# A change to a kernel

A Trainium2 kernel in raw Bass. Each change is traced through the code before it is run; then its result is given, and at the end why.

## The inputs

From the reference program:

~~~python
kernel_name = 'mk_hybrid_d1_jaxref_r8_a42d21'
~~~

The reference program's inputs, by name, type and shape:

~~~text
L0_attn_a_u: float32 [16, 256, 128]
L0_attn_a_W_in: float32 [548, 128]
L0_attn_a_conv_w: float32 [288, 1, 4]
L0_attn_a_conv_b: float32 [288]
L0_attn_a_dt_bias: float32 [4]
L0_attn_a_A_log: float32 [4]
L0_attn_a_D: float32 [4]
L0_attn_a_norm_w: float32 [256]
L0_attn_a_W_out: float32 [128, 256]
L0_attn_b_Win: float32 [512, 128]
L0_attn_b_A_log: float32 [256, 16]
L0_attn_b_WB: float32 [16, 128]
L0_attn_b_WC: float32 [16, 128]
L0_attn_b_Wdt: float32 [256, 128]
L0_attn_b_bdt: float32 [256]
L0_attn_b_dt_bias: float32 [256]
L0_attn_b_gamma: float32 [256]
L0_attn_b_beta: float32 [256]
L0_attn_b_Wout: float32 [128, 256]
L0_ffn_wqkv: float32 [2, 128, 1536]
L0_ffn_q_scale: float32 [2, 64]
L0_ffn_k_scale: float32 [2, 64]
L0_ffn_wo: float32 [2, 512, 128]
L0_ffn_ln_g: float32 [2, 128]
L0_ffn_ln_b: float32 [2, 128]
L0_ffn_w1: float32 [2, 128, 682]
L0_ffn_b1: float32 [2, 682]
L0_ffn_w2: float32 [2, 341, 128]
L0_ffn_b2: float32 [2, 128]
~~~

## The kernel

This version passes the check below. Parts that the changes do not touch are left out, as marked.

~~~python
import numpy as np
import concourse.bass as bass
from concourse import mybir
from contextlib import ExitStack
D, SEQ, BATCH = 128, 256, 16
NT = 2 * SEQ
PAIRS = BATCH // 2
NTOK = BATCH * SEQ
HEADS, DH, WINDOW, DEPTH = 8, 64, 64, 2
INNER = HEADS * DH
HID = 341
HID_TILES = [(0, 128), (128, 128), (256, HID - 256)]
DI = 256
NS = 16
# ... lines 15 to 23 left out
def layout(sizes):
    at, out = 0, {}
# ... lines 26 to 29 left out
FIRST, N_FIRST = layout([
# ... lines 31 to 35 left out
REST, N_REST = layout(
# ... lines 37 to 40 left out
BF, N_BF = layout([("ident16", 128), ("band", 384), ("causal", 384), ("sel", 32 * 128)])
def program(nc, x_in, first_in, rest_in, bf_in, out):
# ... lines 43 to 45 left out
    with ctx:
        def sb(name, shape, dt=f32):
            return ctx.enter_context(nc.sbuf_tensor(name, shape, dt))
        def sem(name):
            return ctx.enter_context(nc.semaphore(name))
        X = sb("X", [128, NTOK])
# ... lines 52 to 54 left out
        def F(name, a=0, b=None, p=128):
            at, n = FIRST[name]
            return first[0:p, at + a:at + (n if b is None else b)]
        def W(name, a=0, b=None, p0=0, p=128):
            at, n = REST[name]
            return rest[p0:p, at + a:at + (n if b is None else b)]
        def T16(name, a=0, b=None, p=128):
            at, n = BF[name]
            return tabs16[0:p, at + a:at + (n if b is None else b)]
        ARENA = 24832
        arena = sb("arena", [128, ARENA])
        used = {}
        def shared(phase, shape):
            at = used.get(phase, 0)
            n = int(np.prod(shape[1:]))
            used[phase] = at + n
            assert used[phase] <= ARENA
            a = arena[0:shape[0], at:at + n]
            if len(shape) == 3:
                a = a.rearrange("p (a b) -> p a b", a=shape[1])
            if len(shape) == 4:
                a = a.rearrange("p (a b c) -> p a b c", a=shape[1], b=shape[2])
            return a
        psum = ctx.enter_context(nc.psum_tensor("psum", [128, 8, 512], f32))
        bank = [psum[:, k, :] for k in range(8)]
        STAT = bank[7]
        XC = sb("XC", [128, NT])
# ... lines 82 to 87 stand in the diff
        ln_mean = sem("ln_mean")
        ln_cen = sem("ln_cen")
        ln_sq = sem("ln_sq")
        ln_var = sem("ln_var")
        ln_log = sem("ln_log")
        ln_rs = sem("ln_rs")
        ln_out = sem("ln_out")
        def ln_pe(pe, n, src):
            pe.wait_ge(ln_in, n + 1)
            nc.tensor.matmul(STAT, F("mean128"), src, start=True, stop=True).then_inc(ln_mean, 1)
            pe.wait_ge(ln_sq, n + 1)
            nc.tensor.matmul(STAT, F("mean128"), LSQ[:, :], start=True, stop=True).then_inc(ln_var, 1)
        def ln_act(act, n):
            act.wait_ge(ln_cen, n + 1)
            nc.scalar.activation(LSQ[:, :], CEN[:, :], ACT.Square).then_inc(ln_sq, 1)
            act.wait_ge(ln_var, n + 1)
            nc.scalar.activation(LLOG[:, :], STAT, ACT.Ln, bias=eps_col[:, :]).then_inc(ln_log, 1)
            act.wait_ge(ln_log, n + 1)
            nc.scalar.activation(LRS[:, :], LLOG[:, :], ACT.Exp, scale=-0.5).then_inc(ln_rs, 1)
        def ln_dve(dve, n, src, dst):
            dve.wait_ge(ln_mean, n + 1)
            nc.vector.tensor_tensor(CEN[:, :], src, STAT, ALU.subtract).then_inc(ln_cen, 1)
            dve.wait_ge(ln_rs, n + 1)
            dve.wait_ge(ln_cen, n + 1)
            nc.vector.tensor_tensor(dst, pair(CEN), pair(LRS), ALU.mult).then_inc(ln_out, 1)
        def pair(t):
            return t[:, :].rearrange("p (b t) -> p b t", b=2)
        eps_col = sb("eps_col", [128, 1])
        floor_col = sb("floor_col", [128, 1])
        unscale_col = sb("unscale_col", [128, 1])
        convW = sb("convW", [128, CONV, 288])
        a_exp = sb("a_exp", [128, 16])
        sg_bias = sb("sg_bias", [128, 2 * NS])
        th_bias = sb("th_bias", [128, 2 * NS])
        dt_bias_b = sb("dt_bias_b", [128, 2])
        out_bias_b = sb("out_bias_b", [128, 1])
        tab = sb("tab", [128, DEPTH, 2, 4, DH])
        b1f = sb("b1f", [128, DEPTH, 6])
        in_first = sem("in_first")
        in_x = sem("in_x")
        in_rest = sem("in_rest")
        pre_a = sem("pre_a")
        pre_aexp = sem("pre_aexp")
        pre_ps = sem("pre_ps")
        pre_fold = sem("pre_fold")
# ... lines 133 to 138 stand in the diff
        sp = sb("sp", [128, 10, 16])
        adt = sb("adt", [128, 16])
        AM = sb("AM", [128, 2, 3, 128])
# ... lines 142 to 149 stand in the diff
        a_sp = sem("a_sp")
        a_spd = sem("a_spd")
        a_adt1 = sem("a_adt1")
        a_adt = sem("a_adt")
        a_xtp = sem("a_xtp")
# ... lines 155 to 177 left out
        HN = sb("HN", [128, NT])
# ... lines 179 to 224 left out
        f_qkt = sem("f_qkt")
        f_vp = sem("f_vp")
        f_v = sem("f_v")
        class Norm:
            def __init__(self, tag):
# ... lines 230 to 259 stand in the diff
        m_wu = sem("m_wu")
        m_vb = sem("m_vb")
# ... lines 262 to 267 stand in the diff
        m_sq = sem("m_sq")
        m_var = sem("m_var")
        m_log = sem("m_log")
        m_rs = sem("m_rs")
        m_n = sem("m_n")
        m_out = sem("m_out")
        m_x = sem("m_x")
        out_done = sem("out_done")
        block = ctx.enter_context(nc.Block())
        LN_A, LN_M = 0, PAIRS
        class Slot:
            def __init__(self, eng, ph, i, j, last=None):
                self.eng, self.ph, self.i, self.j = eng, ph, i, j
                last = j if last is None else last
                self.looped = not isinstance(i, int)
                self.post = 1 <= j and last <= SLOTS
                self.pre = -1 <= j and last <= SLOTS - 2
                self.outer = last + 2 < PAIRS
                self.last = last
# ... lines 287 to 293 left out
            def tokens(self, m):
                at = (self.j + m) % PAIRS * NT
                return bass.ds(self.i * (2 * NT) + at, NT) if self.looped else slice(at, at + NT)
            def wait(self, semaphore, per, n, slot=0):
                self.count(semaphore, 2 * per, per * (SLOTS * self.ph + self.j + slot) + n)
            def wait_pair(self, semaphore, slot):
                self.count(semaphore, 2, PAIRS * self.ph + (self.j + slot) % PAIRS + 1)
            def count(self, semaphore, per_turn, const):
                if not self.looped:
                    if const > 0:
                        self.eng.wait_ge(semaphore, const)
                else:
                    assert const > 0
                    self.eng.wait_ge(semaphore, self.i * per_turn + const)
# ... lines 308 to 310 left out
        def passes(eng, ph, slot):
            for n in (-2, -1, 0, 1):
                slot(Slot(eng, ph, 0, n))
            with eng.Fori(0, 2) as i:
                for j in (2, 3):
                    slot(Slot(eng, ph, i, j, j + 2))
            for n in range(6, PAIRS + 1):
                slot(Slot(eng, ph, 0, n))
            with eng.Fori(0, PAIRS // 2 - 1) as i:
                for j in (PAIRS + 1, PAIRS + 2):
# ... lines 321 to 326 stand in the diff
        @block.sync
        def _(sp_):
            sp_.dma_start(first[:, :], first_in).then_inc(in_first, 16)
            sp_.dma_start(X[:, :], x_in).then_inc(in_x, 16)
            sp_.dma_start(tabs16[:, :], bf_in).then_inc(in_first, 16)
            sp_.dma_start(rest[:, :], rest_in).then_inc(in_rest, 16)
            with sp_.Fori(0, PAIRS) as i:
                sp_.wait_ge(f_x, i + (PAIRS + 1))
                sp_.dma_start(out[:, bass.ds(i * NT, NT)], X[:, bass.ds(i * NT, NT)]).then_inc(out_done, 16)
            sp_.wait_ge(out_done, 16 * PAIRS)
        @block.gpsimd
        def _(pool):
            pool.wait_ge(in_first, 32)
            with pool.Fori(0, PAIRS) as i:
                pool.wait_ge(a_adt, i + 1)
                for q in range(8):
# ... lines 343 to 348 left out
                    nc.gpsimd.tensor_tensor(AM[:, q % 2, 2, :], F("ones"), a[:, 1, :].to_broadcast([128, 128]),
                                            ALU.mult).then_inc(a_am, 1)
            def pool_slot(k):
                if k.outer:
                    if k.j > -2:
                        k.wait_pair(outer.cen, 1)
                    nc.gpsimd.tensor_copy(XC[:, :], X[:, k.tokens(2)]).then_inc(outer.ready, 1)
                if not k.pre:
                    return
                for n in range(8):
                    part = n % 2
                    k.wait(f_prod, 8, n + 1, slot=1)
                    nc.gpsimd.tensor_tensor(CQ[:, part, :], CQ[:, part, :], SQN[:, part, :], ALU.add).then_inc(f_rope, 1)
                    k.wait(f_rope, 8, n + 1, slot=1)
                    k.wait(f_sc, 8, n + 1, slot=1)
                    heads = CQ[:, part, :].rearrange("p (h d) -> p h d", d=DH)
                    nc.gpsimd.tensor_tensor(heads, heads, SC[:, part, :].unsqueeze(2).to_broadcast([128, HEADS, DH]),
                                            ALU.mult).then_inc(f_qk, 1)
            def layers_pool(ph):
# ... lines 368 to 383 stand in the diff
        def _(pe):
            mm = nc.tensor.matmul
            pe.wait_ge(in_first, 32)
            pe.wait_ge(pre_a, 1)
            with pe.Fori(0, PAIRS) as i:
                ln_pe(pe, i + LN_A, XC[:, :])
                pe.wait_ge(ln_out, i + (LN_A + 1))
                for tt in range(4):
                    b, t = divmod(tt, 2)
                    last = mm(bank[5][:, 4 * tt:4 * tt + 4], XN[:, b, 3 + 128 * t:131 + 128 * t],
                              F("a_win", 544, 548), start=True, stop=True)
                last.then_inc(a_dt, 1)
                for k in range(2):
                    for c in range(CONV):
                        last = mm(bank[2 + k][:, :], convW[:, c, 128 * k:128 * k + 128], XN[:, :, c:c + SEQ],
# ... lines 399 to 416 left out
                def segsum(q):
# ... lines 418 to 425 left out
                    mm(seg[:, 256:384], AM[:, q % 2, 1, :], F("le"), start=False, stop=True).then_inc(a_seg, 1)
# ... lines 427 to 509 left out
            def hidden(k, half, m, done):
                at, size = HID_TILES[m]
# ... lines 512 to 546 left out
            def project(k, n):
                tt, part = divmod(n, 2)
# ... lines 549 to 560 left out
            def to_features(k, n):
                part = n % 2
# ... lines 563 to 601 left out
                        flip(k, *k.unit(u))
                    pe_dense(k, 2 * u + 1)
                    if k.unit(u - 1):
                        weigh(k, *k.unit(u - 1))
# ... lines 606 to 649 stand in the diff
            A = nc.scalar.activation
            EXP_LN = "natural_log_exp_and_others"
            nc.scalar.preload_act_table_set(EXP_LN)
            act.wait_ge(in_first, 32)
            A(a_exp[:, :], F("a_alog"), ACT.Exp).then_inc(pre_aexp, 1)
            act.wait_ge(pre_a, 1)
            with act.Fori(0, PAIRS) as i:
                nc.scalar.preload_act_table_set(EXP_LN)
                ln_act(act, i + LN_A)
                act.wait_ge(a_spd, i * 2 + 1)
                A(sp[:, 1, :], sp[:, 0, :], ACT.Abs).then_inc(a_sp, 1)
                act.wait_ge(a_sp, i * 3 + 1)
                A(sp[:, 2, :], sp[:, 1, :], ACT.Exp, scale=-1.0).then_inc(a_sp, 1)
                act.wait_ge(a_spd, i * 2 + 2)
                A(sp[:, 4, :], sp[:, 3, :], ACT.Ln).then_inc(a_sp, 1)
                for k in range(2):
                    act.wait_ge(a_z, i * 6 + (k + 1))
                    A(XA[:, k, :], bank[2 + k][:, :], ACT.Silu, bias=F("a_convb", k, k + 1)).then_inc(a_act, 1)
                for k, (dst, src) in enumerate(((BA, bank[4]), (CA, bank[6]))):
                    act.wait_ge(a_z, i * 6 + (k + 3))
                    A(dst[:, :], src[0:NS, :], ACT.Silu, bias=F("a_convb_bc", k, k + 1, p=NS)).then_inc(a_act, 1)
                for k in range(2):
                    act.wait_ge(a_z, i * 6 + (k + 5))
                    A(ZS[:, k, :], bank[k][:, :], ACT.Silu).then_inc(a_act, 1)
                nc.scalar.preload_act_table_set(EXP_LN)
                for q in range(8):
# ... lines 676 to 678 left out
                    A(LM[:, q % 2, :], bank[q % 2][:, 0:384], ACT.Exp).then_inc(a_lm, 1)
                for k in range(2):
                    act.wait_ge(a_yg, i * 2 + (k + 1))
                    A(YS[:, k, :], Y[:, k, :], ACT.Square).then_inc(a_ysq, 1)
                act.wait_ge(a_ms, i + 1)
                A(LLOG[:, :], STAT, ACT.Ln, bias=eps_col[:, :]).then_inc(a_log, 1)
                act.wait_ge(a_log, i + 1)
                A(LRS[:, :], LLOG[:, :], ACT.Exp, scale=-0.5).then_inc(a_rs, 1)
# ... lines 687 to 712 left out
            def gelus(k):
                for m, (at, size) in enumerate(HID_TILES):
                    k.wait(f_g, 3, m + 1, slot=-1)
                    A(GE[0:size, m, :], HID_BANK[1][m][0:size, :], ACT.Gelu,
                      bias=b1f[0:size, k.layer(-1), 3 + m:4 + m]).then_inc(f_ge, 1)
# ... lines 718 to 725 left out
            def norms(k, n):
                k.wait(f_ss, 8, n + 1, slot=1)
                A(SL[:, n % 2, :], SS[:, n % 2, :], ACT.Ln, bias=floor_col[:, :], scale=SS_SCALE).then_inc(f_sl, 1)
                k.wait(f_sl, 8, n + 1, slot=1)
                A(SR[:, n % 2, :], SL[:, n % 2, :], ACT.Exp, bias=unscale_col[:, :], scale=-0.5).then_inc(f_sr, 1)
            def features(k, n):
                tt, part = divmod(n, 2)
                k.wait(f_xp, 8, n + 1, slot=1)
                A(QKT[k.side(1)][:, 4 * part:4 * part + 4, 128 * tt:128 * tt + 128],
                  bank[QK_BANK[part]].rearrange("p (c t) -> p c t", t=128), ACT.Copy).then_inc(f_qkt, 1)
            def act_dense(k, h):
                def inner_at(semaphore):
                    k.wait(semaphore, 1, 1, slot=-1)
                def outer_at(semaphore):
                    k.wait_pair(semaphore, 2)
# ... lines 741 to 766 left out
                    if u % 2 == 0 and k.unit(u):
                        flipped_act(k, *k.unit(u))
                    act_dense(k, 2 * u + 1)
            def layers_act(ph):
# ... lines 771 to 819 stand in the diff
            v = nc.vector
            TT, TS, STT = v.tensor_tensor, v.tensor_scalar, v.scalar_tensor_tensor
            v.memset(eps_col[:, :], EPS)
            v.memset(floor_col[:, :], SS_FLOOR)
# ... lines 824 to 830 left out
            for c in range(CONV):
                last = TT(convW[:, c, :], F("a_win", 256, 544), F("a_convw", 288 * c, 288 * c + 288), ALU.mult)
            for k in range(2):
                last = TS(F("a_wout", 128 * k, 128 * k + 128), F("a_wout", 128 * k, 128 * k + 128),
                          F("a_normw", k, k + 1), None, ALU.mult)
# ... lines 836 to 838 left out
            with dve.Fori(0, PAIRS) as i:
                xs = X[:, bass.ds(i * NT, NT)]
                v.tensor_copy(XC[:, :], xs).then_inc(ln_in, 1)
                dve.wait_ge(ln_in, i + (LN_A + 1))
                ln_dve(dve, i + LN_A, XC[:, :], XN[:, :, CONV - 1:])
                dve.wait_ge(a_dt, i + 1)
                TT(sp[:, 0, :], bank[5][:, 0:16], F("a_dtb"), ALU.add).then_inc(a_spd, 1)
                dve.wait_ge(a_sp, i * 3 + 2)
                TS(sp[:, 3, :], sp[:, 2, :], 1.0, None, ALU.add).then_inc(a_spd, 1)
                dve.wait_ge(a_spd, i * 2 + 2)
                TS(sp[:, 5, :], sp[:, 3, :], -1.0, None, ALU.add).then_inc(a_adt1, 1)
                dve.wait_ge(a_adt1, i * 7 + 1)
                TS(sp[:, 6, :], sp[:, 5, :], 0.0, None, ALU.is_equal).then_inc(a_adt1, 1)
# ... lines 852 to 854 left out
                TT(sp[:, 4, :], sp[:, 4, :], sp[:, 6, :], ALU.add).then_inc(a_adt1, 1)
                dve.wait_ge(a_adt1, i * 7 + 3)
                v.reciprocal(sp[:, 7, :], sp[:, 5, :])
                TT(sp[:, 4, :], sp[:, 4, :], sp[:, 2, :], ALU.mult).then_inc(a_adt1, 1)
                dve.wait_ge(a_adt1, i * 7 + 4)
                TT(sp[:, 4, :], sp[:, 4, :], sp[:, 7, :], ALU.mult).then_inc(a_adt1, 1)
# ... lines 861 to 947 left out
            def after_feed_forward(k):
# ... lines 949 to 951 left out
                if k.layer(-1) == DEPTH - 1:
                    k.wait(f_r2, 1, 1, slot=-1)
                    xs = X[:, k.tokens(-1)]
# ... lines 955 to 963 left out
            def products(k, n):
                tt, part = divmod(n, 2)
# ... lines 966 to 981 left out
            def clipped(k, n):
                k.wait(f_sr, 8, n + 1, slot=1)
                k.wait(f_qk, 8, n - 1, slot=1)
                TS(SC[:, n % 2, :], SR[:, n % 2, :], NORM_CLIP, None, ALU.min).then_inc(f_sc, 1)
            def dve_dense(k, h):
                def inner_at(semaphore):
                    k.wait(semaphore, 1, 1, slot=-1)
                def outer_at(semaphore):
                    k.wait_pair(semaphore, 2)
# ... lines 991 to 1019 left out
                        probabilities(k, *k.unit(u + 1))
                    dve_dense(k, 2 * u + 1)
                    if u % 2 and k.unit(u):
                        flipped_dve(k, *k.unit(u))
            def layers_dve(ph):
# ... lines 1025 to 1111 stand in the diff
    p = np.arange(128)
    one = np.ones((128, 128), np.float32)
    le = (p[:, None] <= p[None, :]).astype(np.float32)
    strict = (p[:, None] > p[None, :]).astype(np.float32)
    half = np.arange(0, DH, 2, dtype=np.float32)
    inv_freq = (1.0 / 10000.0 ** (half / DH)).astype(np.float32)
    t = np.arange(SEQ, dtype=np.float32)
    freqs = (t[:, None] * inv_freq[None, :]).astype(np.float32).astype(np.float64)
    base = (half.astype(np.float64) + 0.4 * DH) / (1.4 * DH)
    scale = base[None, :] ** ((t.astype(np.float64) - SEQ // 2) / (WINDOW // 2))[:, None]
# ... lines 1122 to 1124 left out
    kinds = [halves(QK_SCALE * cos * scale, 1), halves(cos / scale, 1), halves(QK_SCALE * sin * scale, -1),
             halves(sin / scale, -1)]
# ... lines 1127 to 1136 left out
    sel = np.zeros((128, 32, 128), np.float32)
    for s in range(32):
        for part in range(3):
# ... lines 1140 to 1145 left out
    for name, (at, n) in sizes.items():
# ... lines 1147 to 1149 left out
def kernel(**inputs):
# ... lines 1151 to 1156 left out
    A = {k[10:]: a for k, a in g.items() if k.startswith("L0_attn_a_")}
    B = {k[10:]: a for k, a in g.items() if k.startswith("L0_attn_b_")}
    L = {k[7:]: a for k, a in g.items() if k.startswith("L0_ffn_")}
    def cols(a, n):
# ... lines 1161 to 1191 left out
~~~

## The check

Each version is built for the chip and then run in the instruction-level simulator with its race detector on. The run must end, and the outputs must be finite and agree with the reference within bounds. A version can fail by a data race, a semaphore race, a deadlock, NaN or inf, wrong values, a read of memory that it has not written, or a refusal by the build. The simulator fills memory that was never written with NaN and refuses most reads of bytes that still belong to an earlier tile.

## Change 1, to the kernel above

~~~diff
--- before.py
+++ after.py
@@ -82,6 +82,7 @@
         CEN = sb("CEN", [128, NT])
         LSQ = sb("LSQ", [128, NT])
         LLOG = LRS = LSQ
+        LRS2 = sb("LRS2", [128, NT])
         CEN2 = sb("CEN2", [128, NT])
         LSQ2 = sb("LSQ2", [128, NT])
         ln_in = sem("ln_in")
@@ -133,6 +134,9 @@
         pre_b = sem("pre_b")
         XN = sb("XN", [128, 2, SEQ + CONV - 1])
         ZS = shared("ssd", [128, 2, NT])
+        Y = shared("ssd", [128, 2, NT])
+        YS = shared("ssd", [128, 2, NT])
+        used["mamba"] = used["ssd"]
         XA = shared("ssd", [128, 2, NT])
         BA = shared("ssd", [NS, NT])
         CA = shared("ssd", [NS, NT])
@@ -142,8 +146,6 @@
         LM = shared("ssd", [128, 2, 384])
         MM = shared("ssd", [128, 2, 384])
         XT = shared("ssd", [128, 4, DI])
-        Y = shared("ssd", [128, 2, NT])
-        YS = shared("ssd", [128, 2, NT])
         a_z = sem("a_z")
         a_dt = sem("a_dt")
         a_act = sem("a_act")
@@ -230,30 +232,26 @@
                 (self.ready, self.mean, self.cen, self.sq, self.var, self.log, self.rs, self.out) = (
                     sem(f"{tag}_{x}") for x in ("ready", "mean", "cen", "sq", "var", "log", "rs", "out"))
         inner, outer = Norm("fi"), Norm("fo")
-        used["mamba"] = used["ssd"]
+        DEEP = 4
         XI = shared("mamba", [128, 2, NT])
-        SPB = shared("mamba", [128, 4, 2, NT])
-        U = shared("mamba", [128, 2, NT])
-        LD = shared("mamba", [128, 2, NT])
+        AV = shared("mamba", [128, 2, NT])
+        WV = shared("mamba", [128, 2, NT])
+        LV = shared("mamba", [128, 2, NT])
+        PV = shared("mamba", [128, 2, NT])
+        U = [shared("mamba", [128, 2, NT]) for _ in range(2)]
+        LD = [shared("mamba", [128, 2, NT]) for _ in range(2)]
         BR = shared("mamba", [32, 2, NT])
-        BS = sb("BS", [96, NT], bf16)
-        RG = shared("mamba", [128, 2, NT])
-        AB = shared("mamba", [128, 2, NT])
-        WU = SPB[:, 0, :, :]
-        VB = SPB[:, 1, :, :]
-        HS = SPB[:, 2, :, :]
-        PC = SPB[:, 3, :, :]
-        spread_bank = [(bank[0], bank[1]), (bank[2], bank[3]), (bank[6], bank[7])]
-        m_pr = sem("m_pr")
-        m_ev = sem("m_ev")
-        m_a1 = sem("m_a1")
-        m_a2 = sem("m_a2")
-        m_a3 = sem("m_a3")
-        m_d = sem("m_d")
-        m_u = sem("m_u")
-        m_ld = sem("m_ld")
-        m_bs = sem("m_bs")
-        m_bd = sem("m_bd")
+        BS = [sb(f"BS{k}", [96, NT], bf16) for k in range(2)]
+        RG = shared("mamba", [128, DEEP, NT])
+        AB = shared("mamba", [128, DEEP, NT])
+        WU = shared("mamba", [128, 2, NT])
+        VB = shared("mamba", [128, 2, NT])
+        HS = shared("mamba", [128, 2, NT])
+        PC = shared("mamba", [128, 2, NT])
+        B_BANK, C_BANK, ACC_BANK = (bank[0], bank[2]), (bank[1], bank[3]), (bank[4], bank[5])
+        SIDE = bank[6]
+        STEPS = 2 * NS
+        m_bb = sem("m_bb")
         m_bc = sem("m_bc")
         m_rg = sem("m_rg")
         m_ab = sem("m_ab")
@@ -262,6 +260,27 @@
         m_hs = sem("m_hs")
         m_pc = sem("m_pc")
         m_acc = sem("m_acc")
+        m_in = sem("m_in")
+        m_zp = sem("m_zp")
+        m_zg = sem("m_zg")
+        m_zs = sem("m_zs")
+        m_vp = sem("m_vp")
+        m_abs = sem("m_abs")
+        m_exp = sem("m_exp")
+        m_w = sem("m_w")
+        m_lost = sem("m_lost")
+        m_ln = sem("m_ln")
+        m_max = sem("m_max")
+        m_l1p = sem("m_l1p")
+        m_dt = sem("m_dt")
+        m_dc = sem("m_dc")
+        m_ld = sem("m_ld")
+        m_xp = sem("m_xp")
+        m_xi = sem("m_xi")
+        m_u = sem("m_u")
+        m_bp = sem("m_bp")
+        m_bs = sem("m_bs")
+        m_bd = sem("m_bd")
         m_g = sem("m_g")
         m_mean = sem("m_mean")
         m_cen = sem("m_cen")
@@ -321,6 +340,31 @@
                     slot(Slot(eng, ph, i, j, j + PAIRS - 4))
             for n in (SLOTS - 1, SLOTS):
                 slot(Slot(eng, ph, 0, n))
+        class Turn:
+            def __init__(self, eng, i, j):
+                self.eng, self.i, self.j = eng, i, j
+                self.looped = not isinstance(i, int)
+                self.states = 0 <= j < PAIRS
+                self.before = 1 <= j
+                self.after = j < PAIRS - 1
+            def wait(self, semaphore, per, n, pair=0):
+                const = per * (self.j + pair) + n
+                if self.looped:
+                    assert const > 0
+                    self.eng.wait_ge(semaphore, self.i * (2 * per) + const)
+                elif const > 0:
+                    self.eng.wait_ge(semaphore, const)
+            def tokens(self, m):
+                at = (self.j + m) * NT
+                return bass.ds(self.i * (2 * NT) + at, NT) if self.looped else slice(at, at + NT)
+        def pairs(eng, turn):
+            turn(Turn(eng, 0, -1))
+            turn(Turn(eng, 0, 0))
+            with eng.Fori(0, PAIRS // 2 - 1) as i:
+                for j in (1, 2):
+                    turn(Turn(eng, i, j))
+            turn(Turn(eng, 0, PAIRS - 1))
+            turn(Turn(eng, 0, PAIRS))
         START = (1, 4, 8, 11, 15, 18, 22, 25)
         def item(h, behind):
             return START.index(h - behind) if h - behind in START else None
@@ -368,16 +412,31 @@
                 passes(pool, ph, pool_slot)
             pool.wait_ge(a_x, PAIRS)
             layers_pool(0)
-            with pool.Fori(0, PAIRS) as i:
-                for s in range(NS):
-                    for hf in range(2):
-                        k = 2 * s + hf
-                        pool.wait_ge(m_rg, i * 32 + (k + 1))
+            def pool_turn(t):
+                for k in range(STEPS):
+                    if t.states:
+                        t.wait(m_rg, STEPS, k + 1)
+                        t.wait(m_vb, STEPS, k - 1)
                         if k == 0:
-                            pool.wait_ge(m_u, i + 1)
-                        if k >= 2:
-                            pool.wait_ge(m_vb, i * 32 + (k - 1))
-                        nc.gpsimd.tensor_tensor(WU[:, hf, :], RG[:, hf, :], U[:, hf, :], ALU.mult).then_inc(m_wu, 1)
+                            t.wait(m_u, 1, 1)
+                        nc.gpsimd.tensor_tensor(WU[:, k % 2, :], RG[:, k % DEEP, :], U[t.j % 2][:, k % 2, :],
+                                                ALU.mult).then_inc(m_wu, 1)
+                    if not t.after:
+                        continue
+                    if k == 22:
+                        t.wait(m_ln, 1, 1, pair=1)
+                        t.wait(m_lost, 1, 1, pair=1)
+                        nc.gpsimd.tensor_tensor(LV[:, :, :], LV[:, :, :], AV[:, :, :], ALU.subtract).then_inc(m_l1p, 1)
+                    if k == 24:
+                        t.wait(m_l1p, 1, 1, pair=1)
+                        t.wait(m_max, 2, 2, pair=1)
+                        nc.gpsimd.tensor_tensor(LV[:, :, :], LV[:, :, :], PV[:, :, :], ALU.add).then_inc(m_dt, 1)
+                    if k == 27:
+                        t.wait(m_dt, 1, 1, pair=1)
+                        t.wait(m_xi, 2, 2, pair=1)
+                        t.wait(m_wu, STEPS, STEPS, pair=-1)
+                        nc.gpsimd.tensor_tensor(U[(t.j + 1) % 2][:, :, :], LV[:, :, :], XI[:, :, :], ALU.mult).then_inc(m_u, 1)
+            pairs(pool, pool_turn)
             pool.wait_ge(m_x, PAIRS)
             layers_pool(1)
         @block.tensor
@@ -606,44 +665,88 @@
             def layers_pe(ph):
                 passes(pe, ph, pe_slot)
             layers_pe(0)
-            with pe.Fori(0, PAIRS) as i:
-                ln_pe(pe, i + LN_M, XC[:, :])
-                pe.wait_ge(ln_out, i + (LN_M + 1))
+            def spread(t, s, column, dst, done):
+                mm(dst, T16("sel", 128 * column, 128 * column + 128, p=96), BS[t.j % 2][:, :],
+                   start=True, stop=True).then_inc(done, 1)
+            def spread_b(t, s):
+                t.wait(m_vb, STEPS, 2 * s - 2)
+                if s == 0:
+                    t.wait(m_bs, 3, 3)
+                spread(t, s, s, B_BANK[s % 2], m_bb)
+            def spread_c(t, s):
+                t.wait(m_pc, STEPS, 2 * s - 2)
+                spread(t, s, NS + s, C_BANK[s % 2], m_bc)
+            def statistic(t, source, done):
                 for k in range(2):
-                    mm(bank[k][:, :], W("b_wdt", 128 * k, 128 * k + 128), HN[:, :], start=True, stop=True).then_inc(m_pr, 1)
-                for k in range(4):
-                    mm(bank[2 + k][:, :], W("b_win", 128 * k, 128 * k + 128), HN[:, :], start=True, stop=True).then_inc(m_pr, 1)
-                mm(bank[6][0:32, :], W("b_wbc"), HN[:, :], start=True, stop=True).then_inc(m_pr, 1)
-                pe.wait_ge(m_bs, i * 3 + 3)
-                pe.wait_ge(m_bd, i * 2 + 2)
-                pe.wait_ge(m_ev, i * 4 + 4)
-                pe.wait_ge(m_u, i + 1)
-                def spread(s):
-                    if s >= 3:
-                        pe.wait_ge(m_pc, i * 32 + (2 * s - 4))
-                    mm(spread_bank[s % 3][0][:, :], T16("sel", 128 * s, 128 * s + 128, p=96), BS[:, :], start=True, stop=True)
-                    mm(spread_bank[s % 3][1][:, :], T16("sel", 128 * (NS + s), 128 * (NS + s) + 128, p=96), BS[:, :],
-                       start=True, stop=True).then_inc(m_bc, 1)
-                spread(0)
-                spread(1)
-                for s in range(NS):
-                    if s + 2 < NS:
-                        spread(s + 2)
-                    for hf in range(2):
-                        pe.wait_ge(m_pc, i * 32 + (2 * s + hf + 1))
-                        mm(bank[4 + hf][:, :], F("ident"), PC[:, hf, :], start=s == 0, stop=s == NS - 1).then_inc(m_acc, 1)
-                pe.wait_ge(m_g, i * 2 + 2)
-                for k in range(2):
-                    last = mm(STAT, F("mean256"), Y[:, k, :], start=k == 0, stop=k == 1)
-                last.then_inc(m_mean, 1)
-                pe.wait_ge(m_sq, i * 2 + 2)
-                for k in range(2):
-                    last = mm(STAT, F("mean256"), YS[:, k, :], start=k == 0, stop=k == 1)
-                last.then_inc(m_var, 1)
-                pe.wait_ge(m_n, i * 2 + 2)
-                for k in range(2):
-                    last = mm(STAT, W("b_wout", 128 * k, 128 * k + 128), Y[:, k, :], start=k == 0, stop=k == 1)
-                last.then_inc(m_out, 1)
+                    last = mm(STAT, F("mean256"), source[:, k, :], start=k == 0, stop=k == 1)
+                last.then_inc(done, 1)
+            def pe_ending(t, k):
+                if k == 1:
+                    t.wait(m_g, 2, 2, pair=-1)
+                    t.wait(m_max, 2, 2)
+                    t.wait(m_xi, 2, 2)
+                    statistic(t, Y, m_mean)
+                elif k == 6:
+                    t.wait(m_sq, 2, 2, pair=-1)
+                    statistic(t, YS, m_var)
+                elif k == 11:
+                    t.wait(m_n, 2, 2, pair=-1)
+                    for half in range(2):
+                        last = mm(STAT, W("b_wout", 128 * half, 128 * half + 128), Y[:, half, :], start=half == 0, stop=half == 1)
+                    last.then_inc(m_out, 1)
+            def project_z(t, half):
+                if half == 0:
+                    t.wait(m_bd, 2, 1)
+                else:
+                    t.wait(m_zs, 2, 1)
+                mm(SIDE, W("b_win", 256 + 128 * half, 384 + 128 * half), HN[:, :], start=True, stop=True).then_inc(m_zp, 1)
+            def pe_beginning(t, k):
+                if k == 11:
+                    t.wait(m_in, 1, 1, pair=1)
+                    t.wait(m_zs, 2, 2)
+                    mm(SIDE, F("mean128"), XC[:, :], start=True, stop=True).then_inc(ln_mean, 1)
+                elif k == 14:
+                    pe_wait_ln(t, ln_sq)
+                    mm(SIDE, F("mean128"), LSQ[:, :], start=True, stop=True).then_inc(ln_var, 1)
+                elif k == 18:
+                    pe_wait_ln(t, ln_out)
+                    t.wait(m_x, 1, 1, pair=-1)
+                    for half, dst in enumerate((SIDE, STAT)):
+                        mm(dst, W("b_wdt", 128 * half, 128 * half + 128), HN[:, :], start=True, stop=True).then_inc(m_vp, 1)
+                elif k in (21, 22):
+                    half = k - 21
+                    t.wait(m_max, 2, half + 1, pair=1)
+                    mm((SIDE, STAT)[half], W("b_win", 128 * half, 128 * half + 128), HN[:, :],
+                       start=True, stop=True).then_inc(m_xp, 1)
+                elif k == 24:
+                    t.wait(m_xi, 2, 1, pair=1)
+                    mm(SIDE[0:32, :], W("b_wbc"), HN[:, :], start=True, stop=True).then_inc(m_bp, 1)
+            def pe_wait_ln(t, semaphore):
+                t.wait(semaphore, 1, LN_M + 1, pair=1)
+            def pe_turn(t):
+                if t.states:
+                    spread_b(t, 0)
+                    spread_c(t, 0)
+                    spread_b(t, 1)
+                    spread_c(t, 1)
+                for k in range(STEPS):
+                    if t.states:
+                        if k % 2 == 0 and 2 <= k < STEPS - 2:
+                            spread_b(t, k // 2 + 1)
+                        if k % 2 and 2 <= k < STEPS - 2:
+                            spread_c(t, k // 2 + 1)
+                        if k in (2, 5):
+                            project_z(t, k // 3)
+                    if t.before:
+                        pe_ending(t, k)
+                    if t.after:
+                        pe_beginning(t, k)
+                    if t.states:
+                        t.wait(m_pc, STEPS, k + 1)
+                        if k < 2:
+                            t.wait(m_g, 2, k + 1, pair=-1)
+                        mm(ACC_BANK[k % 2], F("ident"), PC[:, k % 2, :], start=k < 2, stop=k >= STEPS - 2).then_inc(m_acc, 1)
+            pairs(pe, pe_turn)
             layers_pe(1)
         @block.scalar
         def _(act):
@@ -771,49 +874,81 @@
                 nc.scalar.preload_act_table_set(EXP_LN)
                 passes(act, ph, act_slot)
             layers_act(0)
-            with act.Fori(0, PAIRS) as i:
-                nc.scalar.preload_act_table_set(EXP_LN)
-                ln_act(act, i + LN_M)
-                for k in range(2):
-                    act.wait_ge(m_pr, i * 7 + (k + 1))
-                    A(SPB[:, 0, k, :], bank[k][:, :], ACT.Abs, bias=dt_bias_b[:, k:k + 1]).then_inc(m_a1, 1)
-                act.wait_ge(m_a1, i * 2 + 2)
-                A(SPB[:, 1, :, :], SPB[:, 0, :, :], ACT.Exp, scale=-1.0).then_inc(m_a2, 1)
-                act.wait_ge(m_d, i * 8 + 1)
-                A(SPB[:, 3, :, :], SPB[:, 2, :, :], ACT.Ln).then_inc(m_a3, 1)
-                for k in range(2):
-                    act.wait_ge(m_pr, i * 7 + (k + 3))
-                    A(XI[:, k, :], bank[2 + k][:, :], ACT.Copy).then_inc(m_ev, 1)
-                act.wait_ge(m_pr, i * 7 + 7)
-                A(BS[0:32, :], bank[6][0:32, :], ACT.Copy).then_inc(m_bs, 1)
-                act.wait_ge(m_bd, i * 2 + 1)
-                A(BS[32:64, :], BR[:, 0, :], ACT.Copy).then_inc(m_bs, 1)
-                act.wait_ge(m_bd, i * 2 + 2)
-                A(BS[64:96, :], BR[:, 1, :], ACT.Copy).then_inc(m_bs, 1)
-                act.wait_ge(m_d, i * 8 + 8)
-                A(LD[:, :, :], SPB[:, 3, :, :], ACT.Ln).then_inc(m_ld, 1)
-                for k in range(2):
-                    act.wait_ge(m_pr, i * 7 + (k + 5))
-                    A(ZS[:, k, :], bank[4 + k][:, :], ACT.Silu).then_inc(m_ev, 1)
-                act.wait_ge(m_ld, i + 1)
-                for s in range(NS):
-                    for hf in range(2):
-                        k = 2 * s + hf
-                        c = NS * hf + s
-                        if k >= 2:
-                            act.wait_ge(m_wu, i * 32 + (k - 1))
-                        A(RG[:, hf, :], LD[:, hf, :], ACT.Sigmoid, bias=sg_bias[:, c:c + 1], scale=-1.0).then_inc(m_rg, 1)
-                        if k >= 2:
-                            act.wait_ge(m_hs, i * 64 + (2 * k - 2))
-                        A(AB[:, hf, :], LD[:, hf, :], ACT.Tanh, bias=th_bias[:, c:c + 1], scale=-0.5).then_inc(m_ab, 1)
-                nc.scalar.preload_act_table_set(EXP_LN)
-                for k in range(2):
-                    act.wait_ge(m_cen, i * 2 + (k + 1))
-                    A(YS[:, k, :], Y[:, k, :], ACT.Square).then_inc(m_sq, 1)
-                act.wait_ge(m_var, i + 1)
-                A(LLOG[:, :], STAT, ACT.Ln, bias=eps_col[:, :]).then_inc(m_log, 1)
-                act.wait_ge(m_log, i + 1)
-                A(LRS[:, :], LLOG[:, :], ACT.Exp, scale=-0.5).then_inc(m_rs, 1)
+            SIG_TANH = "sigmoid_and_others"
+            def act_ending(t, k):
+                if k == 7:
+                    for half in range(2):
+                        t.wait(m_cen, 2, half + 1, pair=-1)
+                        A(YS[:, half, :], Y[:, half, :], ACT.Square).then_inc(m_sq, 1)
+                elif k == 11:
+                    nc.scalar.preload_act_table_set(EXP_LN)
+                    t.wait(m_var, 1, 1, pair=-1)
+                    A(LRS2[:, :], STAT, ACT.Ln, bias=eps_col[:, :]).then_inc(m_log, 1)
+                    t.wait(m_log, 1, 1, pair=-1)
+                    A(LRS2[:, :], LRS2[:, :], ACT.Exp, scale=-0.5).then_inc(m_rs, 1)
+                    nc.scalar.preload_act_table_set(SIG_TANH)
+            def act_beginning(t, k):
+                if k == 14:
+                    t.wait(ln_cen, 1, LN_M + 1, pair=1)
+                    A(LSQ[:, :], CEN[:, :], ACT.Square).then_inc(ln_sq, 1)
+                elif k == 17:
+                    nc.scalar.preload_act_table_set(EXP_LN)
+                    t.wait(ln_var, 1, LN_M + 1, pair=1)
+                    A(LLOG[:, :], SIDE, ACT.Ln, bias=eps_col[:, :]).then_inc(ln_log, 1)
+                    t.wait(ln_log, 1, LN_M + 1, pair=1)
+                    A(LRS[:, :], LLOG[:, :], ACT.Exp, scale=-0.5).then_inc(ln_rs, 1)
+                    nc.scalar.preload_act_table_set(SIG_TANH)
+                elif k == 21:
+                    nc.scalar.preload_act_table_set(EXP_LN)
+                    t.wait(m_dc, 1, 1)
+                    t.wait(m_u, 1, 1)
+                    for half in range(2):
+                        t.wait(m_vp, 2, half + 1, pair=1)
+                        A(AV[:, half, :], (SIDE, STAT)[half], ACT.Abs, bias=dt_bias_b[:, half:half + 1]).then_inc(m_abs, 1)
+                    t.wait(m_abs, 2, 2, pair=1)
+                    A(AV[:, :, :], AV[:, :, :], ACT.Exp, scale=-1.0).then_inc(m_exp, 1)
+                    t.wait(m_w, 1, 1, pair=1)
+                    A(LV[:, :, :], WV[:, :, :], ACT.Ln).then_inc(m_ln, 1)
+                    nc.scalar.preload_act_table_set(SIG_TANH)
+                elif k in (24, 25):
+                    half = k - 24
+                    t.wait(m_xp, 2, half + 1, pair=1)
+                    A(XI[:, half, :], (SIDE, STAT)[half], ACT.Copy).then_inc(m_xi, 1)
+                elif k == 26:
+                    t.wait(m_bp, 1, 1, pair=1)
+                    t.wait(m_bc, NS, NS, pair=-1)
+                    A(BS[(t.j + 1) % 2][0:32, :], SIDE[0:32, :], ACT.Copy).then_inc(m_bs, 1)
+                elif k in (28, 30):
+                    part = (k - 26) // 2
+                    t.wait(m_bd, 2, part, pair=1)
+                    A(BS[(t.j + 1) % 2][32 * part:32 * part + 32, :], BR[:, part - 1, :], ACT.Copy).then_inc(m_bs, 1)
+                elif k == 31:
+                    nc.scalar.preload_act_table_set(EXP_LN)
+                    t.wait(m_dc, 1, 1, pair=1)
+                    A(LD[(t.j + 1) % 2][:, :, :], WV[:, :, :], ACT.Ln).then_inc(m_ld, 1)
+                    nc.scalar.preload_act_table_set(SIG_TANH)
+            def act_turn(t):
+                for k in range(STEPS):
+                    if t.states:
+                        c = NS * (k % 2) + k // 2
+                        d = LD[t.j % 2][:, k % 2, :]
+                        if k == 0:
+                            t.wait(m_ld, 1, 1)
+                        t.wait(m_wu, STEPS, k + 1 - DEEP)
+                        A(RG[:, k % DEEP, :], d, ACT.Sigmoid, bias=sg_bias[:, c:c + 1], scale=-1.0).then_inc(m_rg, 1)
+                        t.wait(m_hs, 2 * STEPS, 2 * (k + 1 - DEEP))
+                        A(AB[:, k % DEEP, :], d, ACT.Tanh, bias=th_bias[:, c:c + 1], scale=-0.5).then_inc(m_ab, 1)
+                        if k in (6, 9):
+                            half = k // 3 - 2
+                            t.wait(m_zp, 2, half + 1)
+                            t.wait(m_g, 2, 2, pair=-1)
+                            A(ZS[:, half, :], SIDE, ACT.Sigmoid).then_inc(m_zg, 1)
+                    if t.before:
+                        act_ending(t, k)
+                    if t.after:
+                        act_beginning(t, k)
+            pairs(act, act_turn)
+            nc.scalar.preload_act_table_set(EXP_LN)
             layers_act(1)
         @block.vector
         def _(dve):
@@ -1025,87 +1160,105 @@
                 passes(dve, ph, dve_slot)
             layers_dve(0)
             dve.wait_ge(f_x, PAIRS)
-            with dve.Fori(0, PAIRS) as i:
-                xs = X[:, bass.ds(i * NT, NT)]
-                v.tensor_copy(XC[:, :], xs).then_inc(ln_in, 1)
-                dve.wait_ge(ln_in, i + (LN_M + 1))
-                ln_dve(dve, i + LN_M, XC[:, :], pair(HN))
-                z, z1, lg, d = SPB[:, 1, :, :], SPB[:, 2, :, :], SPB[:, 3, :, :], SPB[:, 0, :, :]
-                dve.wait_ge(m_a2, i + 1)
-                TS(z1, z, 1.0, None, ALU.add).then_inc(m_d, 1)
-                dve.wait_ge(m_d, i * 8 + 1)
-                TS(d, z1, -1.0, None, ALU.add).then_inc(m_d, 1)
-                dve.wait_ge(m_d, i * 8 + 2)
-                dve.wait_ge(m_a3, i + 1)
-                TS(z1, d, 0.0, None, ALU.is_equal).then_inc(m_d, 1)
-                dve.wait_ge(m_d, i * 8 + 3)
-                TT(d, d, z1, ALU.add)
-                TT(lg, lg, z1, ALU.add).then_inc(m_d, 1)
-                dve.wait_ge(m_d, i * 8 + 4)
-                v.reciprocal(d, d)
-                TT(lg, lg, z, ALU.mult).then_inc(m_d, 1)
-                dve.wait_ge(m_d, i * 8 + 5)
-                TT(lg, lg, d, ALU.mult)
-                for k in range(2):
-                    last = TS(z[:, k, :], bank[k][:, :], dt_bias_b[:, k:k + 1], 0.0, ALU.add, ALU.max)
-                last.then_inc(m_d, 1)
-                dve.wait_ge(m_d, i * 8 + 6)
-                TT(d, lg, z, ALU.add).then_inc(m_d, 1)
-                dve.wait_ge(m_d, i * 8 + 7)
-                TS(lg, d, 1e-19, None, ALU.max).then_inc(m_d, 1)
-                dve.wait_ge(m_ev, i * 4 + 2)
-                TT(U[:, :, :], d, XI[:, :, :], ALU.mult).then_inc(m_u, 1)
-                dve.wait_ge(m_bs, i * 3 + 1)
-                TT(BR[:, 0, :], bank[6][0:32, :], BS[0:32, :], ALU.subtract).then_inc(m_bd, 1)
-                dve.wait_ge(m_bs, i * 3 + 2)
-                dve.wait_ge(m_bd, i * 2 + 1)
-                TT(BR[:, 1, :], BR[:, 0, :], BS[32:64, :], ALU.subtract).then_inc(m_bd, 1)
-                def times_b(k):
-                    if k % 2 == 0:
-                        dve.wait_ge(m_bc, i * 16 + (k // 2 + 1))
-                    dve.wait_ge(m_wu, i * 32 + (k + 1))
-                    if k >= 2:
-                        dve.wait_ge(m_hs, i * 64 + (2 * k - 2))
-                    TT(VB[:, k % 2, :], WU[:, k % 2, :], spread_bank[k // 2 % 3][0][:, :], ALU.mult).then_inc(m_vb, 1)
-                def states(k):
-                    dve.wait_ge(m_vb, i * 32 + (k + 1))
-                    dve.wait_ge(m_ab, i * 32 + (k + 1))
-                    if k >= 2:
-                        dve.wait_ge(m_pc, i * 32 + (k - 1))
-                    for b in range(2):
-                        cols = slice(SEQ * b, SEQ * b + SEQ)
-                        v.tensor_tensor_scan(HS[:, k % 2, cols], AB[:, k % 2, cols], VB[:, k % 2, cols], 0.0,
-                                             ALU.mult, ALU.add).then_inc(m_hs, 1)
-                def times_c(k):
-                    dve.wait_ge(m_hs, i * 64 + (2 * k + 2))
-                    if k >= 2:
-                        dve.wait_ge(m_acc, i * 32 + (k - 1))
-                    TT(PC[:, k % 2, :], HS[:, k % 2, :], spread_bank[k // 2 % 3][1][:, :], ALU.mult).then_inc(m_pc, 1)
-                times_b(0)
-                times_b(1)
-                states(0)
-                for k in range(2 * NS):
-                    if k >= 1:
-                        times_c(k - 1)
-                    if k + 2 < 2 * NS:
-                        times_b(k + 2)
-                    if k + 1 < 2 * NS:
-                        states(k + 1)
-                times_c(2 * NS - 1)
-                for k in range(2):
-                    dve.wait_ge(m_acc, i * 32 + (k + 31))
-                    dve.wait_ge(m_ev, i * 4 + 4)
-                    TT(Y[:, k, :], ZS[:, k, :], bank[4 + k][:, :], ALU.mult).then_inc(m_g, 1)
-                dve.wait_ge(m_mean, i + 1)
-                for k in range(2):
-                    dve.wait_ge(m_g, i * 2 + (k + 1))
-                    TT(Y[:, k, :], Y[:, k, :], STAT, ALU.subtract).then_inc(m_cen, 1)
-                dve.wait_ge(m_rs, i + 1)
-                for k in range(2):
-                    dve.wait_ge(m_cen, i * 2 + (k + 1))
-                    TT(Y[:, k, :], Y[:, k, :], LRS[:, :], ALU.mult).then_inc(m_n, 1)
-                dve.wait_ge(m_out, i + 1)
-                STT(xs, STAT, out_bias_b[:, :], xs, ALU.add, ALU.add).then_inc(m_x, 1)
+            def times_b(t, k):
+                if k % 2 == 0:
+                    t.wait(m_bb, NS, k // 2 + 1)
+                t.wait(m_wu, STEPS, k + 1)
+                t.wait(m_hs, 2 * STEPS, 2 * k - 2)
+                TT(VB[:, k % 2, :], WU[:, k % 2, :], B_BANK[k // 2 % 2], ALU.mult).then_inc(m_vb, 1)
+            def states(t, k):
+                t.wait(m_vb, STEPS, k + 1)
+                t.wait(m_ab, STEPS, k + 1)
+                t.wait(m_pc, STEPS, k - 1)
+                for b in range(2):
+                    cols = slice(SEQ * b, SEQ * b + SEQ)
+                    v.tensor_tensor_scan(HS[:, k % 2, cols], AB[:, k % DEEP, cols], VB[:, k % 2, cols], 0.0,
+                                         ALU.mult, ALU.add).then_inc(m_hs, 1)
+            def times_c(t, k):
+                if k % 2 == 0:
+                    t.wait(m_bc, NS, k // 2 + 1)
+                t.wait(m_hs, 2 * STEPS, 2 * k + 2)
+                t.wait(m_acc, STEPS, k - 1)
+                TT(PC[:, k % 2, :], HS[:, k % 2, :], C_BANK[k // 2 % 2], ALU.mult).then_inc(m_pc, 1)
+            def dve_ending(t, k):
+                if k in (0, 1):
+                    t.wait(m_acc, STEPS, STEPS - 1 + k, pair=-1)
+                    t.wait(m_zs, 2, k + 1, pair=-1)
+                    TT(Y[:, k, :], ZS[:, k, :], ACC_BANK[k], ALU.mult).then_inc(m_g, 1)
+                elif k in (3, 4):
+                    half = k - 3
+                    t.wait(m_mean, 1, 1, pair=-1)
+                    t.wait(m_g, 2, half + 1, pair=-1)
+                    TT(Y[:, half, :], Y[:, half, :], STAT, ALU.subtract).then_inc(m_cen, 1)
+                elif k in (9, 10):
+                    half = k - 9
+                    t.wait(m_rs, 1, 1, pair=-1)
+                    t.wait(m_cen, 2, half + 1, pair=-1)
+                    TT(Y[:, half, :], Y[:, half, :], LRS2[:, :], ALU.mult).then_inc(m_n, 1)
+                elif k == 13:
+                    xs = X[:, t.tokens(-1)]
+                    t.wait(m_out, 1, 1, pair=-1)
+                    STT(xs, STAT, out_bias_b[:, :], xs, ALU.add, ALU.add).then_inc(m_x, 1)
+            def silu(t, half):
+                t.wait(m_zg, 2, half + 1)
+                TT(ZS[:, half, :], ZS[:, half, :], SIDE, ALU.mult).then_inc(m_zs, 1)
+            def dve_beginning(t, k):
+                if k == 7:
+                    t.wait(ln_cen, 1, LN_M + 1)
+                    TS(XC[:, :], X[:, t.tokens(1)], 1.0, None, ALU.mult).then_inc(m_in, 1)
+                elif k == 12:
+                    t.wait(ln_mean, 1, LN_M + 1, pair=1)
+                    t.wait(m_in, 1, 1, pair=1)
+                    TT(CEN[:, :], XC[:, :], SIDE, ALU.subtract).then_inc(ln_cen, 1)
+                elif k == 16:
+                    t.wait(ln_rs, 1, LN_M + 1, pair=1)
+                    t.wait(ln_cen, 1, LN_M + 1, pair=1)
+                    t.wait(m_bp, 1, 1)
+                    t.wait(m_zp, 2, 2)
+                    TT(HN[:, :], CEN[:, :], LRS[:, :], ALU.mult).then_inc(ln_out, 1)
+                elif k == 19:
+                    t.wait(m_exp, 1, 1, pair=1)
+                    t.wait(m_ld, 1, 1)
+                    TS(WV[:, :, :], AV[:, :, :], 1.0, None, ALU.add).then_inc(m_w, 1)
+                elif k == 20:
+                    for half in range(2):
+                        TS(PV[:, half, :], (SIDE, STAT)[half], dt_bias_b[:, half:half + 1], 0.0,
+                           ALU.add, ALU.max).then_inc(m_max, 1)
+                elif k == 21:
+                    t.wait(m_w, 1, 1, pair=1)
+                    STT(AV[:, :, :], WV[:, :, :], -1.0, AV[:, :, :], ALU.add, ALU.subtract).then_inc(m_lost, 1)
+                elif k in (25, 27):
+                    part = (k - 25) // 2
+                    bs = BS[(t.j + 1) % 2]
+                    t.wait(m_bs, 3, part + 1, pair=1)
+                    if part:
+                        t.wait(m_bd, 2, 1, pair=1)
+                    TT(BR[:, part, :], BR[:, 0, :] if part else SIDE[0:32, :], bs[32 * part:32 * part + 32, :],
+                       ALU.subtract).then_inc(m_bd, 1)
+                elif k == 28:
+                    t.wait(m_dt, 1, 1, pair=1)
+                    t.wait(m_ln, 1, 1, pair=1)
+                    TS(WV[:, :, :], LV[:, :, :], 1e-19, None, ALU.max).then_inc(m_dc, 1)
+            def dve_turn(t):
+                if t.states:
+                    times_b(t, 0)
+                    times_b(t, 1)
+                    states(t, 0)
+                for k in range(STEPS + 1):
+                    if t.states:
+                        if k >= 1:
+                            times_c(t, k - 1)
+                        if k + 2 < STEPS:
+                            times_b(t, k + 2)
+                        if k + 1 < STEPS:
+                            states(t, k + 1)
+                    if t.before:
+                        dve_ending(t, k)
+                    if t.states and k in (4, 7):
+                        silu(t, k // 3 - 1)
+                    if t.after:
+                        dve_beginning(t, k)
+            pairs(dve, dve_turn)
             dve.wait_ge(m_x, PAIRS)
             layers_dve(1)
 def shape_tables():
~~~

### Trace

1. Hunks in the diff's order.
- `LRS2` is added, [128, 512] f32.
- `Y`, `YS` move beside `ZS`, and `used["mamba"]` now starts after those three.
- Mamba buffers are redrawn: `AV`, `WV`, `LV`, `PV`, doubled `U`, `LD`, `BS`, and `RG`, `AB` with `DEEP` = 4 slots. Banks: B 0/2, C 1/3, accumulators 4/5, `SIDE` 6, `STAT` 7. Of the `m_*` semaphores, `m_pr`, `m_ev`, `m_a1`, `m_a2`, `m_a3` and `m_d` go, new ones such as `m_bb` and `m_lost` are added, and the others keep their names.
- `Turn` and `pairs` give turns -1 to 8.
- Pool, PE, ACT and DVE get per-step bodies in which pair j+1's beginning and pair j-1's ending are interleaved with pair j's 32 steps.

2. Arena. Each [128,2,512] tile is 1024 elements. `ZS`, `Y`, `YS` take 3072; `XI` 1024; `AV`..`PV` 4096; `U` and `LD` 4096; `BR` 1024; `RG` and `AB` 4096; `WU`..`PC` 4096. The sum is 21504, at most `ARENA` = 24832. The SBUF growth outside the arena is 2 KiB for `LRS2` and 1 KiB for the second `BS`. Closed.

3. Turn arithmetic. `pairs` runs j = -1, 0, then i = 0..2 with j = 1, 2 (turns 1..6), then 7 and 8. `self.i * (2 * per) + const` at i=1, j=1 with per 32 and n=1 gives 64+33 = 97 = 32·3+1, correct for turn 3. Does the looped `assert const > 0` fail? The smallest case is j=1, pair=-1, n=1, which gives 1. Parities `t.j % 2` hold because the loop steps by two. Closed.

4. Slot reuse in the steady steps.
- Pool writes `WU[:, k % 2]` after `t.wait(m_vb, STEPS, k - 1)`, which covers `times_b(k-2)`.
- ACT writes `RG[:, k % DEEP]` after m_wu k-3, the consumer of k-4. `AB` waits m_hs 2(k-3), both scans of k-4.
- `VB` waits m_hs 2k-2, `HS` waits m_pc k-1, and `PC` waits m_acc k-1.
- `spread_b(s)` waits m_vb 2s-2, the second use of s-2 in that bank. `spread_c` waits m_pc 2s-2.
All these counts match.

5. `SIDE` and `STAT`.
- `project_z` half 0 waits m_bd 2j+1, DVE's read of the B/C projection. Half 1 waits m_zs 2j+1.
- The mean waits m_zs 2j+2. The variance waits ln_sq, which follows ln_cen. The `b_wdt` pair waits ln_out and m_x.
- At k=20 DVE reads `SIDE` and `STAT` with no wait of its own. Could ACT's `Abs` still be reading there? At k=19 DVE waited `m_exp`, issued after `t.wait(m_abs, 2, 2, pair=1)`. Both reads and both matmuls are therefore finished.
- PE's k=21 and 22 wait m_max; k=24 waits m_xi. No bank collision is found. The Trainium skill's PSUM page calls for ordering by bank and quadrant, and these waits supply it.

6. `BS` and `BR`. ACT at k=26 waits `t.wait(m_bc, NS, NS, pair=-1)`, all spreads through turn j-1. The three parts alternate through m_bs and m_bd: DVE 25 after ACT 26, ACT 28 after DVE 25, DVE 27 after ACT 28, ACT 30 after DVE 27. The second `BR` operation has SBUF inputs starting in partitions 0 and 32, a form the earlier kernel also contains. The Vector page warns of a hang on the chip when a later unwaited instruction shares its second read; that is not needed for the verdict.

7. With so many cross waits, is there a cycle? First turn -1, where `t.states` is false. DVE 7 gives m_in, PE 11 ln_mean, DVE 12 ln_cen, ACT 14 ln_sq, PE 14 ln_var, ACT 17 ln_rs, DVE 16 ln_out, PE 18 m_vp, ACT 21 m_exp, DVE 19 m_w, ACT m_ln, DVE 20 m_max, DVE 21 m_lost, Pool 22 m_l1p, Pool 24 m_dt. PE 21/22 and ACT 24/25 supply m_xi, Pool 27 gives m_u, DVE 28 m_dc, and ACT 31 m_ld. Turn -1 ends with m_lost = 1.

8. Turn 0, early steps.
- DVE k=4 `silu` waits m_zg 1 from ACT k=6. ACT needs m_hs 6 (`states(2)`, DVE k=1) and m_zp from PE k=2, which needs m_pc 2 (DVE k=2). This closes.
- DVE k=7 waits ACT k=9, which needs m_hs 12 (`states(5)`, DVE k=4) and PE k=5. This closes.
- DVE k=12 waits PE k=11, reached with m_pc 11 from DVE k=11.
- DVE k=16 waits ACT k=17. Its earlier `times_b(18)` needs RG 18 from ACT k=18, which needs ln_var from PE k=14. This closes.
- DVE k=19 first runs `times_b(21)`, needing WU 21 and so RG 21, issued by ACT k=21 ahead of its beginning part. It then waits m_exp, which needs PE 18. This closes.

9. Turn 0, Pool k=22 against DVE k=21. Pool's loop issues the product for k=22, raising m_wu to 23. It then meets `if k == 22:` with `t.wait(m_ln, 1, 1, pair=1)` and `t.wait(m_lost, 1, 1, pair=1)`. The constant is 1·(0+1)+1 = 2. Only 1 has been given, so Pool stops until DVE gives the second m_lost, and k=23's product lies behind that wait.

10. DVE's k=21 pass in turn 0 runs `times_c(t, 20)`, then `times_b(t, k + 2)`, that is `times_b(t, 23)`, then `states(t, 22)`. Only after these comes `dve_beginning(t, 21)`, whose STT carries `.then_inc(m_lost, 1)`. `times_b(t, 23)` contains `t.wait(m_wu, STEPS, k + 1)`: 32·0+24 = 24.

Who gives the 24th m_wu? Only Pool's product at k=23. Pool is at k=22 waiting for m_lost 2, and DVE is at k=21 waiting for m_wu 24.

11. Can something else break the cycle? m_lost is incremented only in `dve_beginning` at k=21 and m_wu only in `pool_turn`. Each engine's program holds its wait ahead of the needed increment. `DEEP` = 4 lets ACT run ahead but does not advance Pool's `WU`. At k=20 DVE's `times_b(22)` needs m_wu 23, which Pool gives before its stop, so DVE does reach k=21. Turn -1 escaped because both state parts are skipped there.

12. Remaining Pool blocks, briefly. k=24 needs m_max 2 from DVE k=20, whose `times_b(22)` needs only WU 22. k=27 needs m_xi 2 from ACT k=25, whose waits reach back to m_wu 22 and PE k=22. Those offsets leave room; only the k=22 one does not.

13. Weighing. No race, space fault or wrong index was found ahead of this point in the printed lines. The cycle Pool (m_lost 2) and DVE (m_wu 24) is met in turn 0 on every schedule, after which PE and ACT starve as well. The forecast is a hang.

Verdict before the run: it deadlocks (chance of passing: 2 in 100).

### Result

The version failed with a data race.

~~~text
RaceCondition: Serialization hazard (Vector (DVE) instruction with SBUF inputs in different quadrants then Vector (DVE) read through the second SBUF read interface): the earlier instruction is DVE instruction #2310 and engine DVE is only synchronized with DVE instructions through #2309 when the current instruction issues; the earlier instruction's two SBUF tensor inputs start in different quadrants (groups of 32 partitions), the current one has two SBUF tensor inputs or may run in a two-port perf mode (trn2: and reads a quadrant of the earlier one's second input), and the engine does not wait until it is empty before any instruction after the earlier one, the current one included: it can hang.
Earlier instruction:
I-19246 : DVE TensorTensor wait:S[m_bd]>=1 out=[dt.float32@arena_set+12800:[[24832, 32], [1, 512]]] in=[dt.float32@arena_set+12288:[[24832, 32], [1, 512]], dt.bfloat16@BS0_set+16384:[[512, 32], [1, 512]]] op=AluOpType.subtract  update:S[m_bd]++1
Current instruction:
I-19249 : DVE TensorScalarPtr wait:S[m_ln]>=1 out=[dt.float32@arena_set+5120:[[24832, 128], [1, 1024]]] in=[dt.float32@arena_set+6144:[[24832, 128], [1, 1024]], 0.0000000000000000001] op0=AluOpType.max reverse0=False op1=AluOpType.bypass reverse1=False apply_transpose=False is_tensor_scalar_addr=False is_scalar_tensor_tensor=False is_tensor_tensor_scan=False negate_second_output=False  update:S[m_dc]++1
~~~

## Trying a fix

Step 6 named this fault: I-19246 reads `BR` and `BS0` from quadrants 0 and 1, and I-19249 waits for m_ln, not m_bd. An immediate m_bd wait also covers `states`. Mended too: steps 9-10's deadlock, and turn 8's PE wait for m_max 18, which ends at 16.

~~~diff
--- before.py
+++ after.py
@@ -424,5 +424,5 @@
                     if not t.after:
                         continue
-                    if k == 22:
+                    if k == 23:
                         t.wait(m_ln, 1, 1, pair=1)
                         t.wait(m_lost, 1, 1, pair=1)
@@ -684,6 +684,7 @@
                 if k == 1:
                     t.wait(m_g, 2, 2, pair=-1)
-                    t.wait(m_max, 2, 2)
-                    t.wait(m_xi, 2, 2)
+                    if t.states:
+                        t.wait(m_max, 2, 2)
+                        t.wait(m_xi, 2, 2)
                     statistic(t, Y, m_mean)
                 elif k == 6:
@@ -1236,4 +1237,6 @@
                     TT(BR[:, part, :], BR[:, 0, :] if part else SIDE[0:32, :], bs[32 * part:32 * part + 32, :],
                        ALU.subtract).then_inc(m_bd, 1)
+                    if part:
+                        t.wait(m_bd, 2, 2, pair=1)
                 elif k == 28:
                     t.wait(m_dt, 1, 1, pair=1)
~~~

DVE now waits for its second `BR` subtraction before any later read. Pool gives m_wu 24 before it waits for m_lost 2, so DVE's k=21 can finish. Turn 8 skips counts that pairs 0 to 7 cannot supply; its m_g wait still follows the last `STAT` reader. No new count lacks a giver. A fault in left-out lines or a numerical miss remains possible, but a pass is likelier. Chance of passing: 80 in 100.

The patched version passed the check.

The run confirms the patched version in simulation; it was not run on a chip. The m_bd wait cures the hazard. It gives up the overlap between the second `BR` subtraction and DVE's next instruction. The Pool hunk moves one subtraction a step later, and the `t.states` guard drops two waits in turn 8 only. Those two hunks were not tested alone, so the run does not prove that each was needed.

## Why change 1 failed

The deciding rule is in the message and in the Trainium skill's Vector page: by that page's model the later instruction is not held, since its input and output start in the same quadrant as the subtraction's first input and output. A chip could therefore hang too (not run). In the old kernel PE waited for `m_bd` before `spread`, and `times_b(0)` waited for PE's `m_bc`, which covered the same subtraction.

The trace in hindsight. Step 6 recalled the hang and then closed with "that is not needed for the verdict", leaning on "a form the earlier kernel also contains". It never looked for DVE's next instruction in turn -1, where `t.states` is false, nor for a wait that covers the subtraction. Step 13's "No race" fails with it.

The cycle of steps 9 to 11 recounts correctly, but it lies in turn 0, behind the reported hazard, so the failing run did not reach it. Step 13 and the verdict therefore named a later fault than the one that stopped the run. Step 3 checked the smallest looped constant and not the last turn, and so missed the unreachable wait in turn 8 (not run). The patched version has neither.

To carry over. When a rewrite moves a Vector instruction whose two SBUF tensor inputs start in different quadrants, find the later Vector instructions that read a quadrant of its second input through the second SBUF read interface, in the prologue turn too. Each needs, after the first instruction, a wait that covers it, an explicit DRAIN, or a held instruction, which may be the reader itself.
